# A change to a kernel

A Trainium2 kernel in raw Bass for eight cores. Each change is traced through the code before it is run; then its result is given, and at the end why.

## The inputs

From the reference program:

~~~python
kernel_name = 'mk_adj_preln_d2_adj_r2_20bb8a'
~~~

The reference program's inputs, by name, type and shape, before any split over the cores:

~~~text
x: float32 [8, 1024, 128]
adj: float32 [1024, 1024]
L0_gnn_Ws: float32 [3, 128, 128]
L0_gnn_bias: float32 [128]
L1_gnn_weight_1: float32 [128, 128, 7]
~~~

## The kernel

This version passes the check below. Parts that the changes do not touch are left out, as marked.

~~~python
from contextlib import ExitStack
import concourse.bass as bass
from concourse import mybir
F32 = mybir.dt.float32
F16 = mybir.dt.float16
BF16 = mybir.dt.bfloat16
I32 = mybir.dt.int32
ALU = mybir.AluOpType
ACT = mybir.ActivationFunctionType
AX = mybir.AxisListType
CORES = 8
P = 128
EXPONENT = 0x7F800000
ONE_ULP = 1 << 23
BIAS = 127
LEAST_DEGREE = 2.0 ** -45
PART_LOG = 14
PART = 2.0 ** PART_LOG
H_SCALE = 2.0 ** 11
# ... lines 20 to 27 stand in the diff
    HALF = N // 2
    Q = M // 2
    with ExitStack() as ctx:
        def sb(name, shape, dt=F32):
            return ctx.enter_context(nc.sbuf_tensor(name, shape, dt))
        def sem(name):
            return ctx.enter_context(nc.semaphore(name))
        A32 = sb("A32", [P, M, M, P])
        ATh = sb("ATh", [P, M, M, P], F16)
        ATl = sb("ATl", [P, M, M, P], F16)
        AZh = sb("AZh", [P, M, P], F16)
        AZl = sb("AZl", [P, M, P], F16)
        x_in = sb("x_in", [P, M, F])
        xb = sb("xb", [P, M, F])
        xn = sb("xn", [P, M, F])
        x2 = sb("x2", [P, M, F])
        R0 = sb("R0", [P, M, F])
        G = sb("G", [P, M, F])
        HW = sb("HW", [P, M, 2, F])
        HV = sb("HV", [P, M, 4, F])
        XV = sb("XV", [P, M, F])
        R = sb("R", [P, M, F])
# ... lines 50 to 61 stand in the diff
        ones_bf = sb("ones_bf", [P, P], BF16)
        ones_16 = sb("ones_16", [P, 1], F16)
        ones_rows_bf = sb("ones_rows_bf", [5, P], BF16)
# ... lines 65 to 69 left out
        var, sd, r0, nt, nt2, rstd, shift = (sb(n, [P, M]) for n in "var sd r0 nt nt2 rstd shift".split())
        gmax = sb("gmax", [P, M + 1])
        gmax_bf = gmax[:, :].bitcast(BF16).rearrange("p (m h) -> p m h", h=2)
        gpow, scale, back = (sb(n, [P, M + 1]) for n in "gpow scale back".split())
        root_in, root, positive, rinv0, rinv, d0, d1, d2, dp, dinv, drho, dr2 = (
            sb(n, [P, M]) for n in "root_in root positive rinv0 rinv d0 d1 d2 dp dinv drho dr2".split())
        zw0, zrow1, alpha0, alpha1, ev2, ev3, ev4 = (
            sb(n, [P, M]) for n in "zw0 zrow1 alpha0 alpha1 ev2 ev3 ev4".split())
        squares = sb("squares", [P, 5])
        squares_bf = squares[:, :].bitcast(BF16).rearrange("p (m h) -> p m h", h=2)
# ... lines 80 to 87 stand in the diff
        def bank(name):
            return ctx.enter_context(nc.psum_tensor(name, [P, 512], F32))
# ... lines 90 to 111 stand in the diff
            return slice(a * HALF, (a + 1) * HALF)
        def node_tile(t):
            return slice(t * P, (t + 1) * P)
        def tiles(a):
            return range(a * Q, (a + 1) * Q)
        def in_bank(t):
            return slice((t % Q) * F, (t % Q + 1) * F)
        def g_tile(t):
            return psW[t // Q][:, in_bank(t)]
        def y_tile(p, t):
            if p == 2:
                return Y_BANKS[Q + t // 2][:, t % 2 * F:(t % 2 + 1) * F]
# ... lines 124 to 131 stand in the diff
            return p * M + t + 1
        def z_ready(p, k):
            return p * M + k + 1
        def r_count(p, t):
            return {0: 0, 2: M, 3: 2 * M}[p] + t + 1
        def upper_half(ap):
            return ap.bitcast(BF16).rearrange("p (i h) -> p i h", h=2)[:, :, 1]
        block = ctx.enter_context(nc.Block())
        @block.sync
# ... lines 141 to 151 stand in the diff
            for t in range(M):
                sp.wait_ge(result_made, t + 1)
                sp.dma_start(out[t], result[:, t, :]).then_inc(out_landed, 16)
            sp.wait_ge(out_landed, 16 * M)
        @block.gpsimd
        def _(pool):
            nc.gpsimd.memset(ident[:, :], 0.0).then_inc(ident_made, 1)
            pool.wait_ge(ident_made, 1)
            nc.gpsimd.affine_select(out=ident[:, :], in_=ident[:, :], compare_op=ALU.not_equal, fill=1.0, base=0,
                                    pattern=[[-1, P]], channel_multiplier=1).then_inc(ident_made, 1)
            def zero_diagonal(out_ap, in_ap, done):
# ... lines 163 to 180 stand in the diff
            for a in range(2):
                pool.wait_ge(x_landed[a], 16)
                nc.gpsimd.tensor_tensor(xb[:, a * Q:(a + 1) * Q, :], x_in[:, a * Q:(a + 1) * Q, :],
                                        bias_b[:, :].unsqueeze(1).broadcast_to([P, Q, F]), ALU.add).then_inc(xb_done, 1)
            for a in range(2):
                pool.wait_ge(hw_copied, 2 * (a + 1))
                pool.wait_ge(xb_done, a + 1)
                nc.gpsimd.tensor_tensor(R0[:, a * Q:(a + 1) * Q, :], xb[:, a * Q:(a + 1) * Q, :],
                                        HW[:, a * Q:(a + 1) * Q, 0, :], ALU.add).then_inc(r0_done, 1)
            for a in range(2):
                pool.wait_ge(ln_shift, 2 + a)
                t = tiles(a)[3]
                nc.gpsimd.tensor_scalar(xn[:, t, :], x2[:, t, :], rstd[:, t:t + 1], shift[:, t:t + 1],
                                        ALU.mult, ALU.add).then_inc(xn_pool, 1)
            for t in range(M):
                pool.wait_ge(x2_done, t + 1)
                pool.wait_ge(hv_copied, t + 1)
                nc.gpsimd.tensor_tensor(XV[:, t, :], x2[:, t, :], HV[:, t, 3, :], ALU.add).then_inc(xv_made, 1)
        @block.scalar
        def _(act):
            def deviation(call, s):
                act.wait_ge(ln_var, call + 1)
                nc.scalar.activation(sd[:, s], var[:, s], ACT.Sqrt).then_inc(ln_sd, 1)
            def normalise(call, src, ts):
                act.wait_ge(ln_shift, call + 1)
                for t in ts:
                    nc.scalar.activation(xn[:, t, :], src[:, t, :], ACT.Identity, scale=rstd[:, t:t + 1],
                                         bias=shift[:, t:t + 1]).then_inc(xn_act, 1)
            def adjacency_hi(r):
                act.wait_ge(adj_landed[r], 16)
# ... lines 211 to 228 stand in the diff
                                     scale=wback1[:, :]).then_inc(hv_copied, 1)
            act.wait_ge(consts, 5)
# ... lines 231 to 254 stand in the diff
            for k in range(M):
                act.wait_ge(g_copied, k // Q + 1)
                split_hi(0, k, G[:, k, :], zw0[:, k:k + 1])
            for i in range(Q):
                hw_to_sbuf(i)
            act.wait_ge(b_squares, 1)
            nc.scalar.activation(bcols[:, :], squares[:, :], ACT.Sqrt).then_inc(b_roots, 1)
            act.wait_ge(z_scale, 2)
# ... lines 263 to 274 stand in the diff
            act.wait_ge(hv_copied, 1)
            split_hi(2, 0, HV[:, 0, 0, :], c2[:, :])
            hv_to_sbuf(1)
            normalise(2, x2, tiles(1)[:1])
            act.wait_ge(hv_copied, 2)
            split_hi(2, 1, HV[:, 1, 0, :], c2[:, :])
# ... lines 281 to 287 stand in the diff
                for t in range(M):
                    act.wait_ge(r_made, r_count(p - 1, t))
                    split_hi(p, t, R[:, t, :], s[:, :])
        @block.tensor
        def _(pe):
            def norm_transposes(call, ps):
                for t in tiles(call % 2):
                    last = nc.tensor.transpose(ps[:, in_bank(t)], xn[:, t, :], ident[:, :])
                last.then_inc(xT_done, 1)
            def gram_of(blocks, ps):
                for i, b in enumerate(blocks):
                    last = nc.tensor.matmul(ps, upper_half(b), upper_half(b), start=(i == 0), stop=(i == len(blocks) - 1))
                return last
            def gram_bank(s):
                b = [i for i, batch in enumerate(BATCHES) if s in batch][0]
                i = BATCHES[b].index(s)
                return psT[b % 2][:, i * P:(i + 1) * P]
            def adjacency_gram(r):
                pe.wait_ge(adj_landed[r], 16)
                gram_of([A32[:, r, k, :] for k in range(M)], gram_bank(slot(r))).then_inc(gram, 1)
            def batch_total(b):
# ... lines 309 to 339 stand in the diff
                    return AZh[:, t, :], AZl[:, t, :]
# ... lines 341 to 361 stand in the diff
                    pe.wait_ge(r_made, r_count(3, t))
            def product(p, t, ks):
                z, zl = Zh[p % 2], Zl[p % 2]
# ... lines 365 to 374 stand in the diff
                    pe.wait_ge(z_hi, z_ready(p, k))
                    nc.tensor.matmul(y_tile(p, t), h, z[:, k, :], start=first, stop=False)
                    nc.tensor.matmul(y_tile(p, t), l, z[:, k, :], start=False, stop=False)
                    pe.wait_ge(z_lo, z_ready(p, k))
                    last = nc.tensor.matmul(y_tile(p, t), h, zl[:, k, :], start=False,
                                            stop=(k == M - 1 and (p != 2 or t % 2 == 1)))
                    if k == M - 1:
                        last.then_inc(y_done, 1)
# ... lines 383 to 466 stand in the diff
                product(1, t, range(M - 2))
            for t in (0, 1):
                product(1, t, range(M - 2, M))
            for t in range(2, M - 2):
                product(1, t, range(M))
            product(1, M - 2, range(Q))
# ... lines 473 to 479 stand in the diff
            hv_products(1)
            hv_products(2)
            column_of_product(0)
            hv_products(3)
# ... lines 484 to 490 stand in the diff
            hv_products(5)
            column_of_product(3)
            hv_products(6)
            hv_products(7)
            for t in range(M):
                product(2, t, range(Q, M))
            for p in (3, 4):
                for t in (0, 1):
                    product(p, t, range(M - 2))
                for t in (0, 1):
                    product(p, t, range(M - 2, M))
                for t in range(2, M):
                    product(p, t, range(M))
        @block.vector
        def _(dve):
            steps = [0]
            def step(instruction):
                instruction.then_inc(dve_step, 1)
                steps[0] += 1
                return steps[0]
# ... lines 511 to 514 left out
            def norm_variance(ts, statistics):
                for t, n in zip(ts, statistics):
                    dve.wait_ge(dve_step, n)
                    last = nc.vector.bn_aggr(moments[:, t, :], bn6[:, t, :])
                dve.wait_ge(dve_step, step(last))
                s = slice(ts[0], ts[-1] + 1)
                nc.vector.tensor_scalar(var[:, s], moments[:, s, 1], EPS, None, ALU.add).then_inc(ln_var, 1)
            def norm_factors(call, s):
                dve.wait_ge(ln_sd, call + 1)
# ... lines 524 to 531 left out
                nc.vector.scalar_tensor_tensor(shift[:, s], moments[:, s, 0], -1.0, rstd[:, s], ALU.mult,
                                               ALU.mult).then_inc(ln_shift, 1)
            def normalise(src, ts):
                for t in ts:
                    last = nc.vector.tensor_scalar(xn[:, t, :], src[:, t, :], moments[:, t, 0:1], rstd[:, t:t + 1],
                                                   ALU.subtract, ALU.mult)
                last.then_inc(xn_dve, 1)
            def transposed_lo(call, ps):
                h = half(call % 2)
                dve.wait_ge(hT_hi, call + 1)
                nc.vector.scalar_tensor_tensor(hTl[:, h], ps[:, :], 0.0, hTh[:, h], ALU.max, ALU.subtract).then_inc(hT_lo, 1)
            def power_of_two(out_ap, in_ap):
                return step(nc.vector.tensor_scalar(out_ap.bitcast(I32), in_ap.bitcast(I32), EXPONENT, None, ALU.bitwise_and))
            def half_exponent(out_ap, in_ap):
                return step(nc.vector.tensor_scalar(out_ap.bitcast(I32), in_ap.bitcast(I32), 1, EXPONENT,
                                                    ALU.logical_shift_right, ALU.bitwise_and))
            def inverse_power(out_ap, pow_ap, log):
                return nc.vector.tensor_scalar(out_ap.bitcast(I32), pow_ap.bitcast(I32), -1.0,
                                               float((2 * BIAS + log) * ONE_ULP), ALU.mult, ALU.add)
            def inverse_root(out_ap, half_ap, log):
                return nc.vector.tensor_scalar(out_ap.bitcast(I32), half_ap.bitcast(I32), -1.0,
                                               float((SCALE_FIELD + log) * ONE_ULP), ALU.mult, ALU.add)
            def batch_maximum(b):
                dve.wait_ge(gram, sum(len(batch) for batch in BATCHES[:b + 1]))
                n = len(BATCHES[b])
                s = slice(BATCHES[b][0], BATCHES[b][-1] + 1)
                nc.vector.tensor_reduce(gmax[:, s], psT[b % 2][:, 0:n * P].rearrange("p (m i) -> p m i", m=n), AX.X,
                                        ALU.max).then_inc(gram_max, 1)
            def batch_scale(b):
                dve.wait_ge(total, b + 1)
                s = slice(BATCHES[b][0], BATCHES[b][-1] + 1)
                n = half_exponent(gpow[:, s], total_ps[:, s])
                dve.wait_ge(dve_step, n)
# ... lines 565 to 577 stand in the diff
            nc.vector.memset(seed[:, :], 1.0).then_inc(consts, 1)
            nc.vector.memset(ones_bf[:, :], 1.0).then_inc(consts, 1)
# ... lines 580 to 623 stand in the diff
            dve.wait_ge(root_in_ready, 1)
            n = step(nc.vector.reciprocal(rinv0[:, :], root_in[:, :]))
# ... lines 626 to 628 left out
            nc.vector.tensor_reduce(squares[:, 1:2], rinv[:, :], AX.X, ALU.max).then_inc(f_col, 1)
            dve.wait_ge(root_ready, 1)
# ... lines 631 to 636 left out
            dve.wait_ge(f_sum, 1)
            n_f = half_exponent(fpow[:, :], f_ps)
            dve.wait_ge(dve_step, n)
            n_d = step(nc.vector.scalar_tensor_tensor(dinv[:, :], d2[:, :], 1.5, dp[:, :], ALU.add, ALU.mult))
# ... lines 641 to 643 left out
            nc.vector.tensor_scalar(zw0[:, :], dinv[:, :], frinv[:, :], k0[:, :], ALU.mult, ALU.mult).then_inc(z_scale, 1)
            n_c0 = step(nc.vector.tensor_scalar(c0[:, :], frinv[:, :], k0[:, :], None, ALU.mult))
            n_2 = step(nc.vector.tensor_tensor(drho[:, :], rinv[:, :], gmax[:, 1:M + 1], ALU.mult))
            nc.vector.tensor_reduce(squares[:, 0:1], gmax[:, 1:M + 1], AX.X, ALU.max)
            nc.vector.tensor_scalar(squares[:, 4:5], gmax[:, 0:1], 1.0, None, ALU.mult)
# ... lines 649 to 653 left out
            n_sq = step(nc.vector.tensor_reduce(squares[:, 2:3], dr2[:, :], AX.X, ALU.max))
            dve.wait_ge(dve_step, n_c0)
            n_alpha = step(nc.vector.scalar_tensor_tensor(alpha0[:, :], dinv[:, :], c0inv[:, :], back[:, 1:M + 1],
                                                          ALU.mult, ALU.mult))
# ... lines 658 to 666 stand in the diff
                dve.wait_ge(hw_copied, t // 2 + 1)
                nc.vector.scalar_tensor_tensor(R[:, t, :], y_tile(0, t), alpha0[:, t:t + 1], HW[:, t, 1, :],
                                               ALU.mult, ALU.subtract).then_inc(r_made, 1)
            def first_lo(t):
                dve.wait_ge(r_made, r_count(0, t))
# ... lines 672 to 688 stand in the diff
            n_w = step(inverse_power(wscale1[:, :], bound[:, 3:4], PART_LOG + 1))
# ... lines 690 to 692 left out
            n_2 = step(inverse_power(c1k[:, :], dk[:, :], PART_LOG - 2))
# ... lines 694 to 697 left out
            n = step(nc.vector.tensor_scalar(c1[:, :], c1k[:, :], growi[:, :], None, ALU.mult))
# ... lines 699 to 710 stand in the diff
                first_lo(t)
            nc.vector.tensor_scalar(wback1[:, :], bound[:, 3:4], 0.5 / (PART * H_SCALE), None, ALU.mult)
            dve.wait_ge(dve_step, n_w)
            nc.vector.tensor_scalar(q2[:, :], bound[:, 0:1], ROW_ROOT, 1.0, ALU.mult, ALU.add).then_inc(w1_scaled, 1)
            n = step(nc.vector.tensor_scalar(c2inv[:, :], bound[:, 3:4], 4 / PART, None, ALU.mult))
            dve.wait_ge(w1_scaled, 1)
            n_q = power_of_two(q2p[:, :], q2[:, :])
            dve.wait_ge(dve_step, n_c1)
            n_alpha = step(nc.vector.scalar_tensor_tensor(alpha1[:, :], dinv[:, :], c1inv[:, :], back[:, 1:M + 1],
# ... lines 720 to 722 left out
            nc.vector.tensor_scalar(ev2[:, :], back[:, 1:M + 1], c2inv[:, :], None, ALU.mult)
# ... lines 724 to 731 left out
            nc.vector.tensor_scalar(ev3[:, :], back[:, 1:M + 1], c3inv[:, :], None, ALU.mult)
            dve.wait_ge(dve_step, n)
# ... lines 734 to 740 stand in the diff
                                               ALU.mult, ALU.add).then_inc(x2_done, 1)
# ... lines 742 to 748 left out
            norm_variance(tiles(0), [second_state(t) for t in tiles(0)])
# ... lines 750 to 756 stand in the diff
            normalise(x2, tiles(1)[1:3])
# ... lines 758 to 764 stand in the diff
            for p, v, ev, s in ((2, 1, ev2, c3), (3, 2, ev3, c4)):
                for t in range(M):
                    dve.wait_ge(y_done, y_count(p, t // 2 * 2 + 1 if p == 2 else t))
                    nc.vector.scalar_tensor_tensor(R[:, t, :], y_tile(p, t), ev[:, t:t + 1], HV[:, t, v, :], ALU.mult,
                                                   ALU.add).then_inc(r_made, 1)
# ... lines 770 to 774 left out
            for t in range(M):
                dve.wait_ge(y_done, y_count(4, t))
                dve.wait_ge(xv_made, t + 1)
                nc.vector.scalar_tensor_tensor(result[:, t, :], y_tile(4, t), ev4[:, t:t + 1], XV[:, t, :], ALU.mult,
                                               ALU.add).then_inc(result_made, 1)
_INS = ["x", "adj", "L0_gnn_Ws", "L0_gnn_bias", "L1_gnn_weight_1"]
def kernel(**inputs):
# ... lines 782 to 787 left out
    B, N, F = a["x"].shape
    M = N // P
# ... lines 790 to 803 left out
~~~

## The check

Each version is built for the chip and then run in the instruction-level simulator with its race detector on. The run must end, and the outputs must be finite and agree with the reference within bounds. A version can fail by a data race, a semaphore race, a deadlock, NaN or inf, wrong values, a read of memory that it has not written, or a refusal by the build. The simulator fills memory that was never written with NaN and refuses most reads of bytes that still belong to an earlier tile.

## Change 1, to the kernel above

~~~diff
--- before.py
+++ after.py
@@ -20,8 +20,7 @@
 ROW_ROOT = 32.5
 EPS = 1e-5
 SCALE_FIELD = 189
-LOAD_ORDER = (1, 0, 2, 3, 4, 5, 6, 7)
-BATCHES = ((2,), (0, 1), (3,), (4, 5), (6, 7), (8,))
+BATCHES = ((0, 1), (2,), (3,), (4,), (5,), (6,), (7,), (8,))
 def build(nc, x, adj_t, w0, bias, w1, out):
     _, M, F = x.shape
     N = M * P
@@ -50,12 +49,13 @@
         result = sb("result", [P, M, F])
         Zh = [sb(f"Zh{i}", [P, M, F], F16) for i in range(2)]
         Zl = [sb(f"Zl{i}", [P, M, F], F16) for i in range(2)]
+        hT = sb("hT", [P, N])
         hTh = sb("hTh", [P, N], F16)
         hTl = sb("hTl", [P, N], F16)
         wcat = [sb("w0_in", [P, 3, F]), sb("w1_in", [P, 7, F])]
         NB = [3, 4]
-        Wh = [sb(f"Wh{i}", [P, NB[i] * F], F16) for i in range(2)]
-        Wl = [sb(f"Wl{i}", [P, NB[i] * F], F16) for i in range(2)]
+        Wh = sb("Wh", [P, NB[1] * F], F16)
+        Wl = sb("Wl", [P, NB[1] * F], F16)
         bias_b = sb("bias_b", [P, F])
         ident = sb("ident", [P, P])
         ident_bf = sb("ident_bf", [P, P], BF16)
@@ -80,8 +80,8 @@
         fpow, frinv = sb("fpow", [P, 1]), sb("frinv", [P, 1])
         bcols, bcolp = sb("bcols", [P, 5]), sb("bcolp", [P, 5])
         bmax, bdiag, bound = sb("bmax", [5, 1]), sb("bdiag", [5, 5], BF16), sb("bound", [P, 5])
-        wscale1, wback0, wback1, k0, c1k, dk = (
-            sb(n, [P, 1]) for n in "wscale1 wback0 wback1 k0 c1k dk".split())
+        wscale1, wback1, k0, c1k, dk = (
+            sb(n, [P, 1]) for n in "wscale1 wback1 k0 c1k dk".split())
         c0, c0inv, c1, c1inv, c2, c2inv, c3, c3inv, c4, c4inv, grow, growp, growi, q2, q2p, q2i = (
             sb(n, [P, 1]) for n in
             "c0 c0inv c1 c1inv c2 c2inv c3 c3inv c4 c4inv grow growp growi q2 q2p q2i".split())
@@ -90,22 +90,23 @@
         psY = [bank("psY0"), bank("psY1")]
         psT = [bank("psT0"), bank("psT1")]
         psW = [bank(f"psW{i}") for i in range(4)]
-        Y_BANKS = (psY[0], psY[1], psT[1], psW[0], psW[1], psW[2], psW[3], psT[0])
+        Y_BANKS = (psY[0], psY[1], psW[0], psW[1], psW[2], psW[3], psT[0], psT[1])
+        HW_BANKS = Y_BANKS[Q:]
         deg_ps = psY[0][:, 0:M]
         total_ps = psY[1][:, 0:M + 1]
         f_ps = psY[1][:, M + 1:M + 2]
         x_landed = [sem(f"x_landed{a}") for a in range(2)]
         adj_landed = [sem(f"adj_landed{k}") for k in range(M)]
         (w0_landed, w1_landed, bias_landed, out_landed, consts, ident_made, dve_step, w0_ready, w1_ready,
-         gram, gram_max, total, scaled, at_hi, at_lo, zd_hi, zd_lo,
+         gram, gram_max, total, scaled, at_hi, at_lo, at_lo_last, zd_hi, zd_lo,
          ln_var, ln_sd, ln_shift, xn_act, xn_pool, xn_dve, xT_done, hT_hi, hT_lo,
-         w_hi, w_lo, w1_scaled, g_done, hw_done, hw_copied, g_copied, degrees, back_made, root_in_ready, root_ready, f_col, f_sum, z_scale,
+         w_hi, w_lo, w1_scaled, g_done, hw_done, hw_copied, g_copied, degrees, root_in_ready, root_ready, f_col, f_sum, z_scale,
          b_squares, b_roots, b_cols, b_row_ps, b_row, b_bc_ps, b_bound_read,
          z_hi, z_lo, y_done, r_made, r0_done, xb_done, x2_done, hv_ps, hv_copied, xv_made,
          result_made) = (sem(n) for n in """w0_landed w1_landed bias_landed out_landed consts ident_made dve_step w0_ready
-         w1_ready gram gram_max total scaled at_hi at_lo zd_hi zd_lo
+         w1_ready gram gram_max total scaled at_hi at_lo at_lo_last zd_hi zd_lo
          ln_var ln_sd ln_shift xn_act xn_pool xn_dve xT_done hT_hi hT_lo
-         w_hi w_lo w1_scaled g_done hw_done hw_copied g_copied degrees back_made root_in_ready root_ready f_col f_sum z_scale
+         w_hi w_lo w1_scaled g_done hw_done hw_copied g_copied degrees root_in_ready root_ready f_col f_sum z_scale
          b_squares b_roots b_cols b_row_ps b_row b_bc_ps b_bound_read
          z_hi z_lo y_done r_made r0_done xb_done x2_done hv_ps hv_copied xv_made result_made""".split())
         def half(a):
@@ -124,8 +125,6 @@
             return Y_BANKS[t][:, 0:F]
         def slot(r):
             return r + 1
-        def place(r):
-            return LOAD_ORDER.index(r)
         def batch_of(r):
             return [i for i, b in enumerate(BATCHES) if slot(r) in b][0]
         def y_count(p, t):
@@ -141,11 +140,10 @@
         def _(sp):
             def load_block(r):
                 sp.dma_start(A32[:, r, :, :].rearrange("p k i -> p (k i)"), adj_t[r]).then_inc(adj_landed[r], 16)
-            load_block(LOAD_ORDER[0])
             sp.dma_start(x_in[:, 0:Q, :], x[:, 0:Q, :]).then_inc(x_landed[0], 16)
+            sp.dma_start(wcat[0][:, :, :], w0).then_inc(w0_landed, 16)
             sp.dma_start(x_in[:, Q:M, :], x[:, Q:M, :]).then_inc(x_landed[1], 16)
-            sp.dma_start(wcat[0][:, :, :], w0).then_inc(w0_landed, 16)
-            for r in LOAD_ORDER[1:]:
+            for r in range(M):
                 load_block(r)
             sp.dma_start(wcat[1][:, :, :], w1).then_inc(w1_landed, 16)
             sp.dma_start(bias_b[:, :], bias.partition_broadcast(P)).then_inc(bias_landed, 16)
@@ -163,18 +161,26 @@
                 nc.gpsimd.affine_select(out=out_ap, in_=in_ap, compare_op=ALU.not_equal, fill=0.0, base=0,
                                         pattern=[[-1, P]], channel_multiplier=1).then_inc(done, 1)
             def zero_hi(r):
-                pool.wait_ge(at_hi, place(r) + 1)
+                pool.wait_ge(at_hi, r + 1)
                 zero_diagonal(AZh[:, r, :], ATh[:, r, r, :], zd_hi)
             def zero_lo(r):
-                pool.wait_ge(at_lo, place(r) + 1)
+                if r == M - 1:
+                    pool.wait_ge(at_lo_last, 1)
+                else:
+                    pool.wait_ge(at_lo, r + 1)
                 zero_diagonal(AZl[:, r, :], ATl[:, r, r, :], zd_lo)
             pool.wait_ge(w0_landed, 16)
             nc.gpsimd.tensor_tensor(wcat[0][:, 1, :], wcat[0][:, 1, :], wcat[0][:, 0, :], ALU.subtract).then_inc(w0_ready, 1)
             pool.wait_ge(w0_ready, 1)
             nc.gpsimd.tensor_scalar(wcat[0][:, 0, :], wcat[0][:, 0, :], 2.0, 1.0, ALU.mult, ALU.mult).then_inc(w0_ready, 1)
-            for r in LOAD_ORDER:
+            pool.wait_ge(ln_shift, 1)
+            for t in tiles(1):
+                nc.gpsimd.tensor_scalar(xn[:, t, :], x_in[:, t, :], rstd[:, t:t + 1], shift[:, t:t + 1],
+                                        ALU.mult, ALU.add).then_inc(xn_pool, 1)
+            for r in range(M):
                 zero_hi(r)
                 zero_lo(r)
+            pool.wait_ge(z_scale, 1)
             pool.wait_ge(w1_landed, 16)
             nc.gpsimd.tensor_tensor(wcat[1][:, 0:3, :], wcat[1][:, 0:3, :], wcat[1][:, 4:7, :], ALU.add).then_inc(w1_ready, 1)
             pool.wait_ge(bias_landed, 16)
@@ -211,18 +217,23 @@
                 act.wait_ge(scaled, batch_of(r) + 1)
                 nc.scalar.activation(ATh[:, r, :, :], A32[:, r, :, :], ACT.Copy,
                                      scale=scale[:, slot(r):slot(r) + 1]).then_inc(at_hi, 1)
+            def transposed(call, ps):
+                act.wait_ge(xT_done, call + 1)
+                nc.scalar.activation(hT[:, half(call)], ps[:, :], ACT.Relu).then_inc(hT_hi, 1)
             def transposed_hi(call, ps):
                 act.wait_ge(xT_done, call + 1)
                 nc.scalar.activation(hTh[:, half(call % 2)], ps[:, :], ACT.Relu).then_inc(hT_hi, 1)
-            def weights_hi(layer, s):
-                nc.scalar.activation(Wh[layer][:, :], wcat[layer][:, 0:NB[layer], :].rearrange("p k o -> p (k o)"),
-                                     ACT.Copy, scale=s).then_inc(w_hi, 1)
+            def weights_hi():
+                act.wait_ge(w1_scaled, 1)
+                act.wait_ge(w1_ready, 1)
+                nc.scalar.activation(Wh[:, :], wcat[1][:, 0:NB[1], :].rearrange("p k o -> p (k o)"), ACT.Copy,
+                                     scale=wscale1[:, :]).then_inc(w_hi, 1)
             def split_hi(p, k, src, s):
                 nc.scalar.activation(Zh[p % 2][:, k, :], src, ACT.Copy, scale=s).then_inc(z_hi, 1)
             def hw_to_sbuf(i):
                 act.wait_ge(hw_done, i + 1)
-                ps = psW[2 + i % 2][:, :].rearrange("p (t w f) -> p t w f", t=2, w=2)
-                nc.scalar.activation(HW[:, 2 * i:2 * i + 2, :, :], ps, ACT.Copy, scale=wback0[:, :]).then_inc(hw_copied, 1)
+                ps = HW_BANKS[i][:, :].rearrange("p (t w f) -> p t w f", t=2, w=2)
+                nc.scalar.activation(HW[:, 2 * i:2 * i + 2, :, :], ps, ACT.Copy).then_inc(hw_copied, 1)
             def hv_to_sbuf(t):
                 act.wait_ge(hv_ps, t + 1)
                 nc.scalar.activation(HV[:, t, :, :].rearrange("p v f -> p (v f)"), psY[t % 2][:, :], ACT.Copy,
@@ -231,24 +242,18 @@
             nc.scalar.activation(first_root[:, :], seed[:, :], ACT.Sqrt)
             act.wait_ge(ident_made, 2)
             nc.scalar.activation(ident_bf[:, :], ident[:, :], ACT.Copy).then_inc(ident_made, 1)
-            adjacency_hi(1)
             deviation(0, slice(0, M))
             normalise(0, x_in, tiles(0))
             adjacency_hi(0)
-            normalise(0, x_in, tiles(1))
-            act.wait_ge(w0_ready, 2)
-            weights_hi(0, scale[:, 0:1])
-            adjacency_hi(2)
-            transposed_hi(0, psW[2])
-            adjacency_hi(3)
-            transposed_hi(1, psW[3])
-            for r in range(4, M):
+            transposed(0, psW[2])
+            adjacency_hi(1)
+            transposed(1, psW[3])
+            for r in range(2, M):
                 adjacency_hi(r)
-            act.wait_ge(back_made, 1)
             for a in range(2):
                 act.wait_ge(g_done, (a + 1) * Q)
-                nc.scalar.activation(G[:, a * Q:(a + 1) * Q, :].rearrange("p t f -> p (t f)"), psW[a][:, :], ACT.Copy,
-                                     scale=wback0[:, :]).then_inc(g_copied, 1)
+                nc.scalar.activation(G[:, a * Q:(a + 1) * Q, :].rearrange("p t f -> p (t f)"), psW[a][:, :],
+                                     ACT.Copy).then_inc(g_copied, 1)
             act.wait_ge(root_in_ready, 1)
             nc.scalar.activation(root[:, :], root_in[:, :], ACT.Sqrt).then_inc(root_ready, 1)
             act.wait_ge(z_scale, 1)
@@ -263,12 +268,10 @@
             for t in range(M):
                 act.wait_ge(r_made, r_count(0, t))
                 split_hi(1, t, R[:, t, :], zrow1[:, t:t + 1])
-            act.wait_ge(w1_scaled, 1)
-            act.wait_ge(w1_ready, 1)
-            weights_hi(1, wscale1[:, :])
+            weights_hi()
             deviation(1, slice(0, Q))
             normalise(1, x2, tiles(0)[:1])
-            transposed_hi(2, psT[1])
+            transposed_hi(2, psW[0])
             act.wait_ge(z_scale, 3)
             hv_to_sbuf(0)
             deviation(2, slice(Q, M))
@@ -281,7 +284,7 @@
             for t in range(2, M):
                 hv_to_sbuf(t)
                 if t == 2:
-                    transposed_hi(3, psW[0])
+                    transposed_hi(3, psW[1])
                 act.wait_ge(hv_copied, t + 1)
                 split_hi(2, t, HV[:, t, 0, :], c2[:, :])
             for p, s in ((3, c3), (4, c4)):
@@ -309,31 +312,30 @@
                 pe.wait_ge(gram_max, b + 1)
                 s = slice(BATCHES[b][0], BATCHES[b][-1] + 1)
                 nc.tensor.matmul(total_ps[:, s], ones_bf[:, :], gmax_bf[:, s, 1], start=True, stop=True).then_inc(total, 1)
-            def weight_products(out_ps, h_tile, w, layer):
-                h, l = hTh[:, node_tile(h_tile)], hTl[:, node_tile(h_tile)]
-                nc.tensor.matmul(out_ps, h, Wh[layer][:, w], start=True, stop=False)
-                nc.tensor.matmul(out_ps, h, Wl[layer][:, w], start=False, stop=False)
-                return nc.tensor.matmul(out_ps, l, Wh[layer][:, w], start=False, stop=True)
+            def state_weights(out_ps, t, blocks):
+                pe.wait_ge(hT_hi, t // Q + 1)
+                return nc.tensor.matmul(out_ps, hT[:, node_tile(t)], wcat[0][:, blocks, :].rearrange("p k o -> p (k o)"),
+                                        start=True, stop=True)
             def split_degrees(r):
-                pe.wait_ge(at_hi, place(r) + 1)
-                pe.wait_ge(at_lo, place(r) + 1)
+                pe.wait_ge(at_hi, r + 1)
+                pe.wait_ge(at_lo, r + 1)
                 others = [k for k in range(M) if k != r]
                 for part in (ATh, ATl):
                     for k in others:
                         nc.tensor.matmul(deg_ps[:, r:r + 1], part[:, r, k, :], ones_16[:, :],
                                          start=(part is ATh and k == others[0]), stop=False)
-                pe.wait_ge(zd_hi, place(r) + 1)
+                pe.wait_ge(zd_hi, r + 1)
                 nc.tensor.matmul(deg_ps[:, r:r + 1], AZh[:, r, :], ones_16[:, :], start=False, stop=False)
-                pe.wait_ge(zd_lo, place(r) + 1)
+                pe.wait_ge(zd_lo, r + 1)
                 nc.tensor.matmul(deg_ps[:, r:r + 1], AZl[:, r, :], ones_16[:, :], start=False, stop=True).then_inc(degrees, 1)
             def keep_clock_up(ps, n):
                 for _ in range(n):
                     nc.tensor.matmul(ps[:, :], ident_bf[:, :], idle_src[:, :], start=True, stop=True)
             def first_products(t):
-                weight_products(g_tile(t), t, slice(0, F), 0).then_inc(g_done, 1)
+                state_weights(g_tile(t), t, slice(0, 1)).then_inc(g_done, 1)
             def second_products(i):
                 for t in (2 * i, 2 * i + 1):
-                    last = weight_products(psW[2 + i % 2][:, t % 2 * 2 * F:(t % 2 + 1) * 2 * F], t, slice(F, 3 * F), 0)
+                    last = state_weights(HW_BANKS[i][:, t % 2 * 2 * F:(t % 2 + 1) * 2 * F], t, slice(1, 3))
                 last.then_inc(hw_done, 1)
             def adjacency(p, t, k):
                 if p < 2 and k == t:
@@ -341,21 +343,21 @@
                 return ATh[:, t, k, :], ATl[:, t, k, :]
             def bank_free(p, t):
                 if p == 0:
-                    if t in (3, 4):
+                    if t in (2, 3):
                         pe.wait_ge(g_copied, 2)
-                    elif t in (5, 6):
-                        pe.wait_ge(hw_copied, Q)
-                    elif t == 7:
-                        pe.wait_ge(b_bound_read, 1)
+                    elif t >= Q:
+                        pe.wait_ge(hw_copied, t - Q + 1)
                 elif p == 1:
                     pe.wait_ge(r_made, r_count(0, t))
+                    if t == 0:
+                        pe.wait_ge(b_bound_read, 1)
                 elif p == 2:
                     if t % 2 == 0:
                         pe.wait_ge(x2_done, t // 2 + Q + 1)
                 elif p == 3:
                     if t < Q:
                         pe.wait_ge(hv_copied, M)
-                        pe.wait_ge(hT_lo, 4)
+                        pe.wait_ge(hT_lo, 2)
                     else:
                         pe.wait_ge(r_made, r_count(2, (t - Q) * 2 + 1))
                 else:
@@ -365,10 +367,10 @@
                 if ks[0] == 0:
                     bank_free(p, t)
                 if p == 0 and ks[0] == 0:
-                    pe.wait_ge(at_hi, place(t) + 1)
-                    pe.wait_ge(at_lo, place(t) + 1)
-                    pe.wait_ge(zd_hi, place(t) + 1)
-                    pe.wait_ge(zd_lo, place(t) + 1)
+                    pe.wait_ge(at_hi, t + 1)
+                    pe.wait_ge(at_lo, t + 1)
+                    pe.wait_ge(zd_hi, t + 1)
+                    pe.wait_ge(zd_lo, t + 1)
                 for k in ks:
                     first = k == 0 and (p != 2 or t % 2 == 0)
                     h, l = adjacency(p, t, k)
@@ -383,84 +385,79 @@
             def hv_products(t):
                 if t >= 2:
                     pe.wait_ge(hv_copied, t - 1)
-                pe.wait_ge(w_lo, 2)
-                pe.wait_ge(hT_lo, 3 + t // Q)
-                weight_products(psY[t % 2][:, :], t, slice(0, 4 * F), 1).then_inc(hv_ps, 1)
+                pe.wait_ge(w_lo, 1)
+                pe.wait_ge(hT_lo, t // Q + 1)
+                h, l, ps = hTh[:, node_tile(t)], hTl[:, node_tile(t)], psY[t % 2][:, :]
+                nc.tensor.matmul(ps, h, Wh[:, :], start=True, stop=False)
+                nc.tensor.matmul(ps, h, Wl[:, :], start=False, stop=False)
+                nc.tensor.matmul(ps, l, Wh[:, :], start=False, stop=True).then_inc(hv_ps, 1)
             def column_of_product(k):
                 for t in range(M):
                     product(2, t, [k])
             pe.wait_ge(ident_made, 3)
             pe.wait_ge(consts, 5)
+            def gram_and_total(r, ps, fill):
+                adjacency_gram(r)
+                keep_clock_up(ps, fill)
+                batch_total(r)
             keep_clock_up(psT[1], 2)
-            adjacency_gram(1)
-            keep_clock_up(psT[1], 1)
-            batch_total(0)
-            keep_clock_up(psT[1], 6)
             pe.wait_ge(w0_ready, 2)
             gram_of([wcat[0][:, i, :] for i in range(NB[0])], gram_bank(0)).then_inc(gram, 1)
-            adjacency_gram(0)
-            keep_clock_up(psT[0], 1)
-            batch_total(1)
-            adjacency_gram(2)
-            keep_clock_up(psT[1], 1)
-            batch_total(2)
-            adjacency_gram(3)
-            keep_clock_up(psT[0], 1)
+            keep_clock_up(psT[1], 2)
+            gram_and_total(0, psT[1], 1)
+            gram_and_total(1, psT[0], 1)
             pe.wait_ge(xn_act, Q)
             norm_transposes(0, psW[2])
+            gram_and_total(2, psT[1], 1)
+            pe.wait_ge(xn_pool, Q)
+            norm_transposes(1, psW[3])
+            adjacency_gram(3)
+            split_degrees(0)
+            batch_total(3)
             adjacency_gram(4)
             split_degrees(1)
-            batch_total(3)
+            batch_total(4)
+            adjacency_gram(5)
             keep_clock_up(psT[0], 1)
-            pe.wait_ge(xn_act, M)
-            norm_transposes(1, psW[3])
-            adjacency_gram(5)
-            split_degrees(0)
-            keep_clock_up(psT[1], 1)
-            adjacency_gram(6)
             split_degrees(2)
-            pe.wait_ge(w_lo, 1)
-            pe.wait_ge(hT_lo, 1)
+            batch_total(5)
             for t in tiles(0):
                 first_products(t)
-            batch_total(4)
-            pe.wait_ge(hT_lo, 2)
+            adjacency_gram(6)
+            split_degrees(3)
+            batch_total(6)
+            adjacency_gram(7)
+            keep_clock_up(psT[0], 1)
+            batch_total(7)
+            split_degrees(4)
             for t in tiles(1):
                 first_products(t)
-            adjacency_gram(7)
-            split_degrees(3)
-            batch_total(5)
+            split_degrees(5)
             second_products(0)
-            split_degrees(4)
+            split_degrees(6)
             second_products(1)
-            split_degrees(5)
-            keep_clock_up(psT[0], 2)
-            split_degrees(6)
-            keep_clock_up(psT[0], 2)
             split_degrees(7)
-            keep_clock_up(psT[0], 2)
+            second_products(2)
             pe.wait_ge(f_col, 1)
             nc.tensor.matmul(f_ps, ones_bf[:, :], squares_bf[:, 1:2, 1], start=True, stop=True).then_inc(f_sum, 1)
-            keep_clock_up(psT[0], 3)
+            second_products(3)
             for k in range(M):
                 for t in (0, 1):
                     product(0, t, [k])
-            pe.wait_ge(w1_ready, 1)
-            gram_of([wcat[1][:, i, :] for i in range(NB[1])], psT[0][:, 0:P]).then_inc(gram, 1)
             product(0, 2, range(M))
             product(0, 3, range(M))
-            pe.wait_ge(hw_copied, 1)
-            second_products(2)
-            pe.wait_ge(hw_copied, 2)
-            second_products(3)
-            product(0, 4, range(M))
+            product(0, 4, range(Q))
+            pe.wait_ge(r_made, r_count(0, 0))
+            pe.wait_ge(w1_ready, 1)
+            gram_of([wcat[1][:, i, :] for i in range(NB[1])], psY[0][:, 0:P]).then_inc(gram, 1)
+            product(0, 4, range(Q, M))
             product(0, 5, range(M))
             pe.wait_ge(b_cols, 1)
-            nc.tensor.matmul(psT[0][0:5, 0:P], upper_half(bcolp[:, :]), ident_bf[:, :], start=True,
+            nc.tensor.matmul(psY[0][0:5, 0:P], upper_half(bcolp[:, :]), ident_bf[:, :], start=True,
                              stop=True).then_inc(b_row_ps, 1)
             product(0, 6, range(Q))
             pe.wait_ge(b_row, 1)
-            nc.tensor.matmul(psT[0][:, 0:5], ones_rows_bf[:, :], bdiag[:, :], start=True, stop=True).then_inc(b_bc_ps, 1)
+            nc.tensor.matmul(psY[0][:, 0:5], ones_rows_bf[:, :], bdiag[:, :], start=True, stop=True).then_inc(b_bc_ps, 1)
             product(0, 6, range(Q, M))
             product(0, 7, range(M))
             for t in (0, 1):
@@ -473,7 +470,7 @@
             pe.wait_ge(xn_act, M + 1)
             pe.wait_ge(xn_dve, 1)
             pe.wait_ge(xn_pool, 1)
-            norm_transposes(2, psT[1])
+            norm_transposes(2, psW[0])
             product(1, M - 2, range(Q, M))
             product(1, M - 1, range(M))
             hv_products(0)
@@ -484,7 +481,7 @@
             pe.wait_ge(xn_act, M + 2)
             pe.wait_ge(xn_dve, 2)
             pe.wait_ge(xn_pool, 2)
-            norm_transposes(3, psW[0])
+            norm_transposes(3, psW[1])
             column_of_product(1)
             column_of_product(2)
             hv_products(4)
@@ -565,13 +562,18 @@
                 inverse_root(scale[:, s], gpow[:, s], PART_LOG).then_inc(scaled, 1)
                 return n
             def adjacency_lo(r):
-                dve.wait_ge(at_hi, place(r) + 1)
-                nc.vector.scalar_tensor_tensor(ATl[:, r, :, :], A32[:, r, :, :], scale[:, slot(r):slot(r) + 1],
-                                               ATh[:, r, :, :], ALU.mult, ALU.subtract).then_inc(at_lo, 1)
-            def weights_lo(layer, s):
-                dve.wait_ge(w_hi, layer + 1)
-                nc.vector.scalar_tensor_tensor(Wl[layer][:, :], wcat[layer][:, 0:NB[layer], :].rearrange("p k o -> p (k o)"),
-                                               s, Wh[layer][:, :], ALU.mult, ALU.subtract).then_inc(w_lo, 1)
+                dve.wait_ge(at_hi, r + 1)
+                ks = slice(0, M)
+                if r == M - 1:
+                    nc.vector.scalar_tensor_tensor(ATl[:, r, r, :], A32[:, r, r, :], scale[:, slot(r):slot(r) + 1],
+                                                   ATh[:, r, r, :], ALU.mult, ALU.subtract).then_inc(at_lo_last, 1)
+                    ks = slice(0, M - 1)
+                nc.vector.scalar_tensor_tensor(ATl[:, r, ks, :], A32[:, r, ks, :], scale[:, slot(r):slot(r) + 1],
+                                               ATh[:, r, ks, :], ALU.mult, ALU.subtract).then_inc(at_lo, 1)
+            def weights_lo():
+                dve.wait_ge(w_hi, 1)
+                nc.vector.scalar_tensor_tensor(Wl[:, :], wcat[1][:, 0:NB[1], :].rearrange("p k o -> p (k o)"), wscale1[:, :],
+                                               Wh[:, :], ALU.mult, ALU.subtract).then_inc(w_lo, 1)
             def split_lo(p, k, src, s):
                 nc.vector.scalar_tensor_tensor(Zl[p % 2][:, k, :], src, s, Zh[p % 2][:, k, :], ALU.mult,
                                                ALU.subtract).then_inc(z_lo, 1)
@@ -580,44 +582,41 @@
             nc.vector.memset(ones_16[:, :], 1.0).then_inc(consts, 1)
             nc.vector.memset(ones_rows_bf[:, :], 1.0).then_inc(consts, 1)
             nc.vector.memset(idle_src[:, :], 0.0).then_inc(consts, 1)
-            batch_maximum(0)
             dve.wait_ge(x_landed[0], 16)
             statistics = [tile_statistics(t, x_in) for t in tiles(0)]
-            batch_scale(0)
             dve.wait_ge(x_landed[1], 16)
             statistics += [tile_statistics(t, x_in) for t in tiles(1)]
             norm_variance(range(M), statistics)
             norm_factors(0, slice(0, M))
+            batch_maximum(0)
+            batch_scale(0)
             batch_maximum(1)
-            adjacency_lo(1)
             batch_scale(1)
+            adjacency_lo(0)
             batch_maximum(2)
             batch_scale(2)
-            adjacency_lo(0)
-            dve.wait_ge(scaled, 2)
-            weights_lo(0, scale[:, 0:1])
+            adjacency_lo(1)
             batch_maximum(3)
+            batch_maximum(4)
+            batch_scale(3)
             adjacency_lo(2)
-            batch_scale(3)
-            transposed_lo(0, psW[2])
+            batch_scale(4)
+            batch_maximum(5)
             adjacency_lo(3)
-            batch_maximum(4)
-            transposed_lo(1, psW[3])
-            batch_scale(4)
+            batch_scale(5)
+            batch_maximum(6)
             adjacency_lo(4)
-            batch_maximum(5)
+            batch_scale(6)
+            batch_maximum(7)
             adjacency_lo(5)
-            n_last_power = batch_scale(5)
-            dve.wait_ge(dve_step, n_last_power)
-            to_back = float((2 * BIAS - SCALE_FIELD - PART_LOG) * ONE_ULP)
-            n_back = step(nc.vector.tensor_scalar(back[:, :].bitcast(I32), gpow[:, :].bitcast(I32), to_back, None, ALU.add))
+            dve.wait_ge(dve_step, batch_scale(7))
+            n_back = step(nc.vector.tensor_scalar(back[:, :].bitcast(I32), gpow[:, :].bitcast(I32),
+                                                  float((2 * BIAS - SCALE_FIELD - PART_LOG) * ONE_ULP), None, ALU.add))
             nc.vector.tensor_scalar(k0[:, :], scale[:, 0:1], 1 / 4, 2.0 ** 40, ALU.mult, ALU.min)
+            adjacency_lo(6)
+            adjacency_lo(7)
+            dve.wait_ge(degrees, M)
             dve.wait_ge(dve_step, n_back)
-            nc.vector.tensor_scalar(wback0[:, :], back[:, 0:1], 1 / H_SCALE, None, ALU.mult).then_inc(back_made, 1)
-            for r in (6, 7):
-                adjacency_lo(r)
-            dve.wait_ge(degrees, M)
-            dve.wait_ge(back_made, 1)
             nc.vector.scalar_tensor_tensor(root_in[:, :], deg_ps, LEAST_DEGREE, back[:, 1:M + 1], ALU.max,
                                            ALU.mult).then_inc(root_in_ready, 1)
             n_pos = step(nc.vector.tensor_scalar(positive[:, :], deg_ps, 0.0, None, ALU.is_gt))
@@ -658,9 +657,6 @@
             for k in range(M):
                 dve.wait_ge(z_hi, z_ready(0, k))
                 split_lo(0, k, G[:, k, :], zw0[:, k:k + 1])
-            dve.wait_ge(gram, M + 2)
-            dve.wait_ge(dve_step, n_sq)
-            nc.vector.tensor_reduce(squares[:, 3:4], psT[0][:, 0:P], AX.X, ALU.max).then_inc(b_squares, 1)
             dve.wait_ge(dve_step, n_alpha)
             def first_sum(t):
                 dve.wait_ge(y_done, t + 1)
@@ -672,17 +668,22 @@
                 dve.wait_ge(z_hi, z_ready(1, t))
                 split_lo(1, t, R[:, t, :], zrow1[:, t:t + 1])
             first_sum(0)
+            first_sum(1)
+            dve.wait_ge(gram, M + 2)
+            dve.wait_ge(dve_step, n_sq)
+            nc.vector.tensor_reduce(squares[:, 3:4], psY[0][:, 0:P], AX.X, ALU.max).then_inc(b_squares, 1)
+            first_sum(2)
             dve.wait_ge(b_roots, 1)
             nc.vector.tensor_scalar(bcolp[:, :].bitcast(I32), bcols[:, :].bitcast(I32), EXPONENT, None,
                                     ALU.bitwise_and).then_inc(b_cols, 1)
-            first_sum(1)
+            first_sum(3)
             dve.wait_ge(b_row_ps, 1)
-            n = step(nc.vector.tensor_reduce(bmax[:, :], psT[0][0:5, 0:P], AX.X, ALU.max))
+            n = step(nc.vector.tensor_reduce(bmax[:, :], psY[0][0:5, 0:P], AX.X, ALU.max))
             dve.wait_ge(dve_step, n)
             nc.vector.tensor_scalar(bdiag[:, :], ident_bf[0:5, 0:5], bmax[:, :], None, ALU.mult).then_inc(b_row, 1)
-            first_sum(2)
+            first_sum(4)
             dve.wait_ge(b_bc_ps, 1)
-            nc.vector.tensor_scalar(bound[:, :], psT[0][:, 0:5], 2.0, 2.0 ** -50, ALU.mult, ALU.max).then_inc(b_bound_read, 1)
+            nc.vector.tensor_scalar(bound[:, :], psY[0][:, 0:5], 2.0, 2.0 ** -50, ALU.mult, ALU.max).then_inc(b_bound_read, 1)
             dve.wait_ge(b_bound_read, 1)
             n = step(nc.vector.tensor_scalar(grow[:, :], bound[:, 2:3], ROW_ROOT, 1.0, ALU.mult, ALU.add))
             n_dk = step(nc.vector.tensor_scalar(dk[:, :], bound[:, 1:2], bound[:, 4:5], None, ALU.mult))
@@ -699,12 +700,11 @@
             dve.wait_ge(dve_step, n)
             nc.vector.tensor_scalar(zrow1[:, :], dinv[:, :], c1[:, :], None, ALU.mult).then_inc(z_scale, 1)
             n_c1 = step(inverse_power(c1inv[:, :], c1[:, :], 0))
-            for t in range(3, 6):
-                first_sum(t)
-            for t in range(3):
+            first_sum(5)
+            for t in range(4):
                 first_lo(t)
             first_sum(6)
-            for t in range(3, 6):
+            for t in range(4, 6):
                 first_lo(t)
             first_sum(7)
             for t in range(6, M):
@@ -734,7 +734,7 @@
             nc.vector.tensor_scalar(c4[:, :], c3[:, :], q2i[:, :], None, ALU.mult).then_inc(z_scale, 1)
             dve.wait_ge(dve_step, n_4)
             n_ev = step(nc.vector.tensor_scalar(ev4[:, :], back[:, 1:M + 1], c4inv[:, :], None, ALU.mult))
-            weights_lo(1, wscale1[:, :])
+            weights_lo()
             def second_state(t):
                 dve.wait_ge(y_done, y_count(1, t))
                 nc.vector.scalar_tensor_tensor(x2[:, t, :], y_tile(1, t), alpha1[:, t:t + 1], R0[:, t, :],
@@ -750,7 +750,7 @@
             norm_factors(1, slice(0, Q))
             normalise(x2, tiles(0)[1:3])
             statistics = [second_state(t) for t in tiles(1)[:2]]
-            transposed_lo(2, psT[1])
+            transposed_lo(2, psW[0])
             statistics += [second_state(t) for t in tiles(1)[2:]]
             norm_variance(tiles(1), statistics)
             norm_factors(2, slice(Q, M))
@@ -758,7 +758,7 @@
             dve.wait_ge(z_scale, 3)
             hv_lo(0)
             hv_lo(1)
-            transposed_lo(3, psW[0])
+            transposed_lo(3, psW[1])
             for t in range(2, M):
                 hv_lo(t)
             dve.wait_ge(dve_step, n_ev)
~~~

### Trace

1. Hunks, in order.
- BATCHES becomes eight batches; LOAD_ORDER and `place` go.
- SBUF gains `hT` [P,N] F32 (4 KiB); the layer-0 `Wh`/`Wl` pair goes (1.5 KiB); `wback0` goes.
- `Y_BANKS` is reordered and `HW_BANKS = Y_BANKS[Q:]` added; semaphore `at_lo_last` is added and `back_made` removed.
- SP: load order changes.
- Pool: takes the layer-0 normalisation of tiles 4..7 and raises `xn_pool`; waits `z_scale`.
- ACT: `transposed` writes `hT`; `normalise(0, x_in, tiles(1))` is removed; unscaled G and HW copies.
- PE: fp32 `state_weights`, new gram order, w1 gram and bounds moved to psY[0], `hT_lo`/`w_lo` thresholds lowered, transposes 2 and 3 moved to psW[0] and psW[1].
- DVE: split last `adjacency_lo`, new batch order, new `first_sum` order.

2. Sizes. The bank `[P, 512]` filled by `slice(0, 4 * F)` gives F=128; there are eight tiles, so M=8 and Q=4. SBUF grows by about 2.5 KiB. The largest buffers are A32 (32 KiB) and ATh, ATl and HV (16 KiB each), so no space question arises. `state_weights` multiplies `hT` F32 by `wcat[0]` F32 with 128 or 256 output columns, inside one bank.

3. Gram banks. Is a bank overwritten before its maximum is read? Batch 0 holds slots 0 and 1 in psT[0], two completed groups; `batch_maximum(0)` waits `gram` 2. Batch b>0 holds r=b in psT[b%2]. `adjacency_gram(3)` reuses psT[1] after `batch_total(1)`, which waited `gram_max` 2; `adjacency_gram(7)` reuses psT[1] after `batch_total(5)`. The filler on psT[0] before `batch_total(7)` follows `batch_total(6)`, hence `gram_max` 7. These writes are ordered by those waits.

4. Totals bank psY[1]. The DVE order is now `batch_maximum(3)`, `batch_maximum(4)`, `batch_scale(3)`. PE's `batch_total(4)` waits `gram_max` 5, given before `batch_scale(3)` reads `total_ps[:, 4:5]`. PE may therefore write column 5 of psY[1] while DVE reads column 4 of that bank, and `split_degrees(1)` between them adds no wait on that read. The bytes are disjoint, but the Trainium skill's PSUM page says a collision goes by bank and quadrant, not address. This is a possible conflict, dependent on timing; every other pair runs scale(b) before maximum(b+1).

5. First-layer transposes and `hT`. `transposed(0)` waits `xT_done` 1 and raises `hT_hi` to 1; `transposed(1)` raises it to 2. `second_products(0)` overwrites psW[2] after `hT_hi` 1, so ACT has read that bank. `second_products(1)` overwrites psW[3] using tiles 2 and 3, which wait only for 1, but `first_products` of tiles 4..7 already waited for 2 on PE. psT[0] and psT[1] are free for i=2,3 after `batch_total(7)`.

6. Does the new front cycle? ACT `adjacency_hi(1)` follows `transposed(0)`, which needs PE through `gram_and_total(1)`, which needs `batch_maximum(1)`; DVE reaches that without ACT beyond `ln_sd`. `adjacency_lo(0)` needs `at_hi` 1, given before `transposed(0)`. `batch_scale(5)` needs `total` 6, after `split_degrees(2)`, which needs `at_lo` 3, given by `adjacency_lo(2)` earlier on DVE. `split_degrees(3)` needs `at_lo` 4, given by `adjacency_lo(3)` before `batch_scale(6)`. `zero_lo(7)` waits `at_lo_last` 1, which its own instruction raises; `split_degrees(7)` waits `at_lo` 8. The front runs through.

7. Product banks. Pass 0 uses psY0, psY1, psW0..3, psT0, psT1. `if t in (2, 3)` waits `g_copied` 2; t=4..7 wait `hw_copied` 1..4. The w1 gram in psY[0] follows `pe.wait_ge(r_made, r_count(0, 0))`, so `y_tile(0, 0)` has been read. Pass 1 tile 0 waits `b_bound_read`. The bank moves agree.

8. Does any shared counter keep a stale threshold? `xn_act` first. ACT's `normalise` loop increments once per tile. Its calls after the change are `normalise(0, x_in, tiles(0))`, 4 increments; `normalise(1, x2, tiles(0)[:1])`, 1; and `normalise(2, x2, tiles(1)[:1])`, 1. The final value is 6. Before the change the removed call added 4, making 8=M before layer 1.

9. The PE waits: `pe.wait_ge(xn_act, Q)` asks 4 and passes. The old `pe.wait_ge(xn_act, M)` is replaced by `pe.wait_ge(xn_pool, Q)`. But the lines before the second-layer transposes stand as unchanged context: `pe.wait_ge(xn_act, M + 1)` asks 9, and `pe.wait_ge(xn_act, M + 2)` asks 10. Could another increment raise it? `xn_act` is raised only inside ACT's `normalise`; Pool raises `xn_pool`, DVE `xn_dve`. The ACT body is printed through these calls, kept and changed hunks together, with none extra.

10. Trace of the stop. PE issues `product(1, M - 2, range(Q))`, then waits for 9 ahead of `norm_transposes(2, psW[0])`. ACT passes call 1 (value 5) and stops in `transposed_hi(2, psW[0])` on `xT_done` 3, which only PE's blocked transposes give. DVE stops at `transposed_lo(2, psW[0])` waiting `hT_hi` 3, or earlier on `y_done`. The second-half `normalise(2, …)` lies behind ACT's stop, and even reaching it would give only 6. The wait cannot be met on any schedule.

11. `xn_pool` has the mirror fault: call 0 raises it to 4, while `pe.wait_ge(xn_pool, 1)` and `pe.wait_ge(xn_pool, 2)` remain, so they no longer guard Pool's tile 3 and tile 7 of layer 2. That would race on `xn`, but PE never passes the preceding `xn_act` wait.

12. Ranking. The unmet `xn_act` 9 is certain on every schedule. The psY[1] overlap comes earlier in the run but is possible only if the timing, or the detector's rule, makes it count. The `xn_pool` race is masked. The forecast is a deadlock: PE held at `xn_act` M+1, with ACT and DVE waiting behind it.

Verdict before the run: it deadlocks (chance of passing: 3 in 100).

### Result

The version failed with a data race.

~~~text
PsumBankConflict: PSUM bank conflict (core 0): PE WRITE(psY1) and the earlier DVE READ(psY1) both use PSUM bank 1, partitions 0-31, and nothing orders them: the earlier instruction is DVE instruction #41 and engine PE is only synchronized with DVE instructions through #40.
Prior Instruction I-2465 : DVE TensorScalarPtr wait:S[total]>=4 out=[dt.int32@gpow_set+4:[[9, 128], [1, 1]]] in=[dt.int32@psY1_set+4:[[512, 128], [1, 1]], 1, 2139095040] op0=AluOpType.logical_shift_right reverse0=False op1=AluOpType.bitwise_and reverse1=False apply_transpose=False is_tensor_scalar_addr=False is_scalar_tensor_tensor=False is_tensor_tensor_scan=False negate_second_output=False  update:S[dve_step]++1
Current Instruction I-462 :  PE Matmult wait:S[gram_max]>=5 out=[dt.float32@psY1_set+5:[[512, 128], [1, 1]]] in=[dt.bfloat16@gmax_set+11:[[18, 128], [2, 1]], dt.bfloat16@ones_bf_set:[[128, 128], [1, 128]]] start_tensor_calc=True stop_tensor_calc=True tile_size=(128, 128) tile_position=(0, 0)  update:S[total]++1
~~~

## Trying a fix

Step 4 found this fault: `batch_scale(3)` is DVE #41, reading `psY1_set+4` under `total` 4. PE's `batch_total(4)`, writing `psY1_set+5`, waits for `gram_max` 5, which orders it only through DVE #40. The scale must precede `batch_maximum(4)`. Steps 8 to 11's stale counts, and a lost 1/H_SCALE, also need mending.

~~~diff
--- before.py
+++ after.py
@@ -220,5 +220,5 @@
             def transposed(call, ps):
                 act.wait_ge(xT_done, call + 1)
-                nc.scalar.activation(hT[:, half(call)], ps[:, :], ACT.Relu).then_inc(hT_hi, 1)
+                nc.scalar.activation(hT[:, half(call)], ps[:, :], ACT.Relu, scale=1 / H_SCALE).then_inc(hT_hi, 1)
             def transposed_hi(call, ps):
                 act.wait_ge(xT_done, call + 1)
@@ -468,7 +468,7 @@
                 product(1, t, range(M))
             product(1, M - 2, range(Q))
-            pe.wait_ge(xn_act, M + 1)
+            pe.wait_ge(xn_act, Q + 1)
             pe.wait_ge(xn_dve, 1)
-            pe.wait_ge(xn_pool, 1)
+            pe.wait_ge(xn_pool, Q + 1)
             norm_transposes(2, psW[0])
             product(1, M - 2, range(Q, M))
@@ -479,7 +479,7 @@
             column_of_product(0)
             hv_products(3)
-            pe.wait_ge(xn_act, M + 2)
+            pe.wait_ge(xn_act, Q + 2)
             pe.wait_ge(xn_dve, 2)
-            pe.wait_ge(xn_pool, 2)
+            pe.wait_ge(xn_pool, Q + 2)
             norm_transposes(3, psW[1])
             column_of_product(1)
@@ -598,6 +598,6 @@
             adjacency_lo(1)
             batch_maximum(3)
+            batch_scale(3)
             batch_maximum(4)
-            batch_scale(3)
             adjacency_lo(2)
             batch_scale(4)
~~~

`gram_max` 5 now follows the column 4 read, and `batch_total(3)` needs only `gram_max` 4, so no cycle arises. `xn_act` and `xn_pool` reach Q, Q + 1 and Q + 2. The old `wback0` was `back[:, 0:1]` over H_SCALE, and `scale` times `back` is 1; the power of two at `hT` restores the values of G and HW. The main risk is a later race or wrong value that the early stop hid, since some lines are not printed. Chance of passing: 77 in 100.

The patched version passed the check.

The run confirms that the hunks together pass. It tests none alone, so neither the counts nor the scale at `hT` is proven separately, and the patched version was not run on a chip. The reorder cures the fault and gives up the change's early `batch_maximum(4)`. "The scale must precede `batch_maximum(4)`" is too strong: PE could instead wait for `scaled` 4 before `batch_total(4)` writes.

## Why change 1 failed

The rule is the message's own: same bank and partitions, with nothing ordering the pair. Disjoint columns do not help. The original kernel ran every `batch_scale(b)` before `batch_maximum(b+1)`, so `gram_max` also covered the previous read.

A chip can be harmed: the Trainium skill's PSUM page says that such an overlap raises `PSUM_COLLISION`, and that colliding reads mostly return wrong data. Whether these two overlap is timing, not run.

The trace in hindsight. Step 4 found the exact pair, then called it "a possible conflict, dependent on timing"; step 12 put it second, "possible only if the timing, or the detector's rule, makes it count". The detector, as its message says, counts accesses that nothing orders. Step 4 had itself shown that PE takes no wait on that read before it writes, so the detector had grounds to object without measured overlap. It met this in the first phase, far before PE could reach `pe.wait_ge(xn_act, M + 1)`.

The stop of steps 8 to 10 recounts correctly: `xn_act` is 5 where 9 is asked, and could reach 6 at most. It is a later fault that no run reached. The patched version lacks it: its waits are `Q + 1` and `Q + 2`. The `xn_pool` thresholds of step 11 were raised to the same two values.

Step 1 noted the G and HW copies losing their scale, but no step followed the dropped `1 / H_SCALE`.

To carry over. When a change moves a consumer's PSUM read behind a later increment on the same engine, check that the wait before the next write to that bank still covers the read. Treat accesses by two different engines to one bank in the same 32-partition quadrant, with nothing ordering them, as a detector failure even when the columns differ, and rank the failure by when the run meets it.
